# A change to a kernel

A Trainium2 kernel in raw Bass. Each change is traced through the code before it is run; then its result is given, and at the end why.

## The inputs

From the reference program:

~~~python
kernel_name = 'mk_adaln_d2_jaxref_r8_89d2e4'
~~~

The reference program's inputs, by name, type and shape:

~~~text
L0_attn_inputs: float32 [1, 2048, 128]
L0_attn_WQ: float32 [128, 128]
L0_attn_WK: float32 [128, 128]
L0_attn_WV: float32 [128, 128]
L0_ffn_Wr: float32 [128, 16]
L0_ffn_br: float32 [16]
L0_ffn_W1: float32 [16, 128, 512]
L0_ffn_b1: float32 [16, 512]
L0_ffn_W2: float32 [16, 512, 128]
L0_ffn_b2: float32 [16, 128]
L0_c: float32 [1, 128]
L0_wmod: float32 [128, 768]
L1_attn_W_qkvb: float32 [3088, 128]
L1_attn_W_o: float32 [128, 1024]
L1_attn_ln_g: float32 [128]
L1_attn_ln_b: float32 [128]
L1_ffn_gate_w: float32 [128, 16]
L1_ffn_gate_b: float32 [16]
L1_ffn_w1: float32 [16, 128, 176]
L1_ffn_b1: float32 [16, 176]
L1_ffn_w3: float32 [16, 128, 176]
L1_ffn_b3: float32 [16, 176]
L1_ffn_w2: float32 [16, 176, 128]
L1_ffn_b2: float32 [16, 128]
L1_ffn_sw1: float32 [128, 352]
L1_ffn_sb1: float32 [352]
L1_ffn_sw3: float32 [128, 352]
L1_ffn_sb3: float32 [352]
L1_ffn_sw2: float32 [352, 128]
L1_ffn_sb2: float32 [128]
L1_c: float32 [1, 128]
L1_wmod: float32 [128, 768]
~~~

## The kernel

This version passes the check below. Parts that the changes do not touch are left out, as marked.

~~~python
from contextlib import ExitStack
import concourse.bass as bass
from concourse import mybir
ALU = mybir.AluOpType
ACT = mybir.ActivationFunctionType
AX_X = mybir.AxisListType.X
F32 = mybir.dt.float32
BF16 = mybir.dt.bfloat16
I32 = mybir.dt.int32
U32 = mybir.dt.uint32
P = 128
EPS = 1e-5
def after(eng, sem, n):
    if isinstance(n, int) and n <= 0:
        return
    eng.wait_ge(sem, n)
def settle(eng, passed):
    eng.sem_inc(passed, 1)
def run_tiles(eng, n, unroll, work):
    deepest = max(lag for lag, _ in work)
    head = (-(-deepest // unroll) + 1) * unroll
    for s in range(head):
        for lag, stage in work:
            if 0 <= s - lag:
                stage(s - lag, (s - lag) % unroll, (s - lag) // unroll)
    with eng.Fori(head // unroll, n // unroll) as j:
        for u in range(unroll):
            for lag, stage in work:
                stage(unroll * j + (u - lag), (u - lag) % unroll, j + (u - lag) // unroll)
    for s in range(n, n + deepest):
        for lag, stage in work:
            if s - lag < n:
                stage(s - lag, (s - lag) % unroll, (s - lag) // unroll)
def build(nc, x, WQ, WK, WV, Wr0, br0, W1, b1, W2, b2, c01, wmod0, wmod1,
          WqkvbT, WoT, ln_g, ln_b, Wr1, br1, w1, b1e, w3, b3e, w2, b2e,
          sw1, sb1, sw3, sb3, sw2, sb2, out):
    T, D = x.shape
    NT = T // P
    E = Wr0.shape[1]
    H0 = W1.shape[2]
    C0 = H0 // P
    H1 = w1.shape[2]
    K1 = H1 // 2
# ... lines 44 to 51 left out
    TOPK = 2
    NB = 8
    SLOTS = -(-(TOPK * T // P + E - 1) // NB) * NB
# ... lines 55 to 63 left out
    with ExitStack() as ctx:
        def sb(name, shape, dt=F32):
            return ctx.enter_context(nc.sbuf_tensor(name, shape, dt))
        def sem(name):
            return ctx.enter_context(nc.semaphore(name))
# ... lines 69 to 72 left out
        W1s = big[:, 0:E * H0]
        W2s = big[:, E * H0:2 * E * H0]
        o13, o2, ob = 0, 2 * E * H1, 2 * E * H1 + 2 * E * D
        w13s = big[:, o13:o13 + 2 * E * H1]
        w2s = big[0:K1, o2:o2 + 2 * E * D]
        bias_big = sb("bias_big", [P, E * H0])
        b2B = sb("b2B", [P, E * D])
# ... lines 80 to 92 left out
        before = sb("before", [P, P], BF16)
# ... lines 94 to 104 left out
        gB = sb("gB", [P, 2, 2, D])
# ... lines 106 to 110 left out
        gates = sb("gates", [P, 2, NT, 2])
# ... lines 112 to 139 left out
        yg = [big[:, ob + 2 * D * b:ob + 2 * D * (b + 1)] for b in range(4)]
# ... lines 141 to 152 left out
        ld_w0, ld_w1, ld_l1 = sem("ld_experts0"), sem("ld_experts1"), sem("ld_layer1")
# ... lines 154 to 166 left out
                "normed": sem(name + "_normed"),
            }
        def ln_measure(dve, n, src, t, b):
            settle(dve, passed)
            dve.bn_stats(n["stats"][:, b % 2, :], src).then_inc(n["moments"], 1)
            dve.wait_ge(n["moments"], 2 * t + 1)
            settle(dve, passed)
            dve.bn_aggr(n["mv"][:, b, :], n["stats"][:, b % 2, :]).then_inc(n["moments"], 1)
        def ln_deviation(act, n, t, b):
            act.wait_ge(n["moments"], 2 * t + 2)
            act.activation(n["r"][:, b, 0:1], n["mv"][:, b, 1:2], ACT.Ln, bias=eps[:, :]).then_inc(n["rstd"], 1)
            act.wait_ge(n["rstd"], 2 * t + 1)
            act.activation(n["r"][:, b, 1:2], n["r"][:, b, 0:1], ACT.Exp, scale=-0.5).then_inc(n["rstd"], 1)
        def ln_scale(dve, n, src, t, b):
            dve.wait_ge(n["rstd"], 2 * t + 2)
            dve.tensor_scalar(n["xn"][b], src, n["mv"][:, b, 0:1], n["r"][:, b, 1:2],
                              ALU.subtract, ALU.mult).then_inc(n["normed"], 1)
        PICK, RANK, GATE = 10, 4, 4
# ... lines 185 to 206 left out
                "picked": sem(n + "picked"),
                "exps": sem(n + "exps"),
                "rank": sem(n + "rank"),
                "placed": sem(n + "placed"),
# ... lines 211 to 217 left out
        def pe_transpose(pe, r, t, b):
            pe.wait_ge(r["ln"]["normed"], t + 1)
            after(pe, r["h"], t)
            pe.transpose(r["xT_ps"], r["ln"]["xn"][b], ident[:, :]).then_inc(r["xT"], 1)
        def act_modulate(act, r, t, b):
            act.wait_ge(r["xT"], t + 1)
            after(act, r["logits"], t - 1)
            act.activation(r["hb"][:, b % 2, :], r["xT_ps"], ACT.Identity,
                           bias=r["ss"][0], scale=r["ss"][1]).then_inc(r["h"], 1)
        def pe_logits(pe, r, t, b):
            pe.wait_ge(r["h"], t + 1)
            pe.matmul(r["logits_ps"][:, b % 2, :], r["hb"][:, b % 2, :], Wr[:, r["layer"], :],
                      start=True, stop=True).then_inc(r["logits"], 1)
        def dve_pick(dve, r, t, b, q):
# ... lines 232 to 264 left out
        def act_exps(act, r, t, b, q):
            if b % 2 == 0:
                return
            h, g = b // 2, 2 * q + b // 2
            act.wait_ge(r["picked"], PICK * g + 7)
            after(act, r["gated"], GATE * (g - 1))
            act.activation(r["ex"][:, h, :], r["dx"][:, h, :], ACT.Exp).then_inc(r["exps"], 1)
        def pe_rank(pe, r, t, b, q):
            if b % 2 == 0:
                return
            h, g = b // 2, 2 * q + b // 2
            pe.wait_ge(r["picked"], PICK * (g + 1))
            after(pe, r["placed"], RANK * (g - 1) + 2)
            for i in range(2):
                o = r["rank_ps"][:, i, :]
                pe.matmul(o, before[:, :], r["pick"][:, h, i, :], start=True, stop=False)
                if i:
                    pe.matmul(o, ones[:, :], r["pick"][:, h, 0, :], start=False, stop=False)
                pe.matmul(o, ones[:, :], macc[:, r["layer"], 0, :], start=False, stop=False)
                last = pe.matmul(o, ones[:, :], macc[:, r["layer"], 1, :], start=False, stop=True)
            last.then_inc(r["rank"], 1)
        def dve_place(dve, r, t, b, q):
# ... lines 287 to 293 left out
            dve.tensor_tensor(macc[:, r["layer"], :, :], macc[:, r["layer"], :, :], r["pick"][:, h, :, :],
                              ALU.add).then_inc(r["placed"], 1)
# ... lines 296 to 308 left out
            dve.wait_ge(r["placed"], k + 4)
            dve.tensor_scalar(r["at"][:, h, :], r["pf"][:, h, :], 1.0, None, ALU.mult).then_inc(r["gated"], 1)
            dve.wait_ge(r["gated"], GATE * g + 2)
            dve.tensor_tensor(gates[:, r["layer"], bass.ds(t - 1, 2), :],
                              r["ex"][:, h, 2 * E:2 * E + 4].rearrange("p (i k) -> p i k", i=2),
                              r["se"][:, h, 1, :].unsqueeze(2).to_broadcast([P, 2, 2]),
                              ALU.mult).then_inc(r["gated"], 1)
        def pool_double(pool, r, t, b):
            pool.wait_ge(r["ln"]["normed"], t + 1)
            settle(pool, passed)
            pool.tensor_copy(rows[:, b, 1, 0:D], rows[:, b, 0, 0:D]).then_inc(r["doubled"], 1)
            pool.tensor_copy(rows[:, b, :, D:RW].rearrange("p k a -> p (k a)").bitcast(I32),
                             result_row[:, bass.ds(t, 1), :].rearrange("p a k -> p (a k)")).then_inc(r["doubled"], 1)
        def pool_send(pool, r, t, b, q):
            if b % 2 == 0:
                return
            h, g = b // 2, 2 * q + b // 2
            pool.wait_ge(r["gated"], GATE * g + 3)
            pool.wait_ge(r["doubled"], 2 * t + 2)
            settle(pool, passed)
            for i in range(2):
                for k in range(TOPK):
                    c = 2 * i + k
                    pool.indirect_dma_start(xs[r["layer"]], bass.IndirectOffsetOnAxis(r["at"][:, h, c:c + 1], 0),
                                            rows[:, b - 1 + i, k, :], None).then_inc(r["sent"][h], 16)
        outgoing = [rows[:, b, 0, 0:D] for b in range(4)]
        ln1, ln2, ln3, ln4, ln5 = (layer_norm(f"ln{k}", outgoing if k in (2, 5) else None) for k in range(1, 6))
        small = [bank[:, 6, 2 * E * i:2 * E * (i + 1)].rearrange("p (i e) -> p i e", i=2) for i in range(2)]
        router0 = router(0, ln2, (mcol[:, 0, 2:3], mcol[:, 0, 3:4]), *small,
                         bank[:, 5, 0:P])
        router1 = router(1, ln5, (mcol[:, 1, 2:3], mcol[:, 1, 3:4]), *small,
# ... lines 340 to 343 left out
        routers = [router0, router1]
# ... lines 345 to 353 left out
        e_x = [sem(f"e_x{b}") for b in range(NB)]
        e_y = [sem(f"e_y{b}") for b in range(NB)]
        e_xT, e_xTc, e_h, e_hb, e_hT, e_hTc, e_o, e_yo = (
            sem("e_xT"), sem("e_xTc"), sem("e_hidden"), sem("e_hb"), sem("e_hT"), sem("e_hTc"),
            sem("e_out"), sem("e_yo"))
        e_silu, e_act = sem("e_silu"), sem("e_act")
        d_x = sem("d_x")
        d_g = [sem(f"d_results{b}") for b in range(4)]
        w2_scaled, w2_steps = sem("w2_scaled"), sem("w2_steps")
        d_xT, d_h, d_q, d_k, d_v, d_b = sem("d_xT"), sem("d_h"), sem("d_q"), sem("d_k"), sem("d_v"), sem("d_beta")
        DS = 9
        d_eb = sem("d_exp_beta")
        d_e, d_f, d_qk, d_sum = sem("d_exp"), sem("d_feature"), sem("d_qk"), sem("d_sums")
# ... lines 367 to 369 left out
        g_x, g_st = sem("g_x"), sem("g_stored")
        g_g = [sem(f"g_results{b}") for b in range(4)]
        def zero_rows(eng, l, first, count):
            eng.wait_ge(t_ready, l + 1)
            with eng.Fori(0, count // 4) as j:
                n = [eng.value_load(tbl[0:1, bass.ds(4 * j + (first + i + 2 * P), 1)], min_val=0, max_val=T)
                     for i in range(4)]
# ... lines 377 to 382 stand in the diff
            return xres[:, bass.ds(t * D, D)]
        block = ctx.enter_context(nc.Block())
        @block.sync
        def _(sp):
            sp.dma_start(cT[:, :], c01).then_inc(ld_c, 16)
            sp.dma_start(xres[:, :].rearrange("p (t d) -> p t d", d=D),
                         x.rearrange("(t p) d -> p t d", p=P)).then_inc(ld_x, 16)
            sp.dma_start(wmod[:, 0, :], wmod0).then_inc(ld_c, 16)
            sp.dma_start(wmod[:, 1, :], wmod1).then_inc(ld_c, 16)
            for k, w in enumerate((WQ, WK, WV)):
                sp.dma_start(Wa[:, k, :], w).then_inc(ld_attn, 16)
            for k, (w, b) in enumerate(((Wr0, br0), (Wr1, br1))):
                sp.dma_start(Wr[:, k, :], w).then_inc(ld_router, 16)
                sp.dma_start(brB[:, k, :], all_row(b, E)).then_inc(ld_router, 16)
            sp.dma_start(W1s.rearrange("p (e h) -> p e h", e=E), W1.rearrange("e d h -> d e h")).then_inc(ld_w0, 16)
            sp.dma_start(W2s.rearrange("p (e c d) -> p e c d", e=E, c=C0),
                         W2.rearrange("e (c p) d -> p e c d", p=P)).then_inc(ld_w0, 16)
            sp.dma_start(bias_big[:, :], all_row(b1.rearrange("e h -> (e h)"), E * H0)).then_inc(ld_w0, 16)
            sp.dma_start(b2B[:, :], all_row(b2.rearrange("e d -> (e d)"), E * D)).then_inc(ld_w0, 16)
            sp.dma_start(Wqkvb[:, :], WqkvbT).then_inc(ld_l1, 16)
            sp.dma_start(Wo[:, :, :], WoT.rearrange("(c p) d -> p c d", p=P)).then_inc(ld_l1, 16)
            for k, w in enumerate((ln_g, ln_b)):
                sp.dma_start(lnB[:, k, :], all_row(w, D)).then_inc(ld_l1, 16)
            for k, (w, b) in enumerate(((sw1, sb1), (sw3, sb3))):
                sp.dma_start(sw13[:, k, :], w).then_inc(ld_l1, 16)
                for c, (a, m) in enumerate(SC):
                    sp.dma_start(sb13[0:m, k, c:c + 1], b[a:a + m].rearrange("(p a) -> p a", a=1)).then_inc(ld_l1, 16)
            for c, (a, m) in enumerate(SC):
                sp.dma_start(sw2s[0:m, c, :], sw2[a:a + m, :]).then_inc(ld_l1, 16)
            sp.dma_start(sb2r[:, :], sb2.rearrange("(a n) -> a n", a=1)).then_inc(ld_l1, 16)
            sp.wait_ge(s_consts, 2)
            for l in range(2):
# ... lines 415 to 421 stand in the diff
                def load(t, b, q):
                    row = sp.value_load(tbl[0:1, bass.ds(t, 1)], min_val=0, max_val=ROWS - P)
                    if l or not (isinstance(t, int) and t < NB):
                        sp.wait_ge(e_xT, l * SLOTS + t - NB + 1)
                        settle(sp, passed)
                        sp.wait_ge(e_y[b], 16 * (l * (SLOTS // NB) + q))
                        settle(sp, passed)
                    sp.dma_start(xg[b], xs[l][bass.ds(row, P), :]).then_inc(e_x[b], 16)
# ... lines 430 to 435 stand in the diff
                        settle(sp, passed)
                    sp.dma_start(yg[b], ys[l].rearrange("(n k) d -> n (k d)", k=TOPK)[bass.ds(t * P, P), :]
                                 ).then_inc((d_g, g_g)[l][b], 16)
                    if l and (not isinstance(t, int) or t >= 3):
                        put(t - 3)
                def put(t):
# ... lines 442 to 448 stand in the diff
            sp.wait_ge(g_st, 16 * NT)
        @block.gpsimd
        def _(pool):
# ... lines 452 to 460 left out
            pool.iota(result_row[:, :, :], [[TOPK * P, NT], [1, TOPK]], base=0, channel_multiplier=TOPK)
# ... lines 462 to 482 left out
            def window(t, b, q):
# ... lines 484 to 486 left out
                pool.tensor_copy(hwin[:, b, :], hT[:, bass.ds(t * P, P)]).then_inc(a_win, 1)
            run_tiles(pool, NT, 2, [(2, window)])
            pool.wait_ge(a_kv, NT - 1)
            pool.tensor_copy(hwin[:, 0, 0:2 * BAND], hT[:, T:T + 2 * BAND]).then_inc(a_win, 1)
            def scale_w2(t, b, q):
# ... lines 492 to 501 stand in the diff
                    settle(pool, passed)
                    pool.indirect_dma_start(ys[l], bass.IndirectOffsetOnAxis(xg[b][:, D:RW].bitcast(I32), 0), yo[b], None,
                                            bounds_check=TOPK * T - 1, oob_is_err=False).then_inc(e_y[b], 16)
                return stage
            run_tiles(pool, SLOTS, NB, [(4, scatter_results(0))])
            def product(t, b, q):
                pool.wait_ge(d_f, 2 * t + 2)
                pool.tensor_tensor(rf[:, 0:HD], ef[:, 0:HD], ef[:, HD:2 * HD], ALU.mult).then_inc(d_qk, 1)
            def residual(t, b, q):
                pool.wait_ge(ln4["normed"], t + 1)
                pool.tensor_tensor(ya[b], ln4["xn"][b], lnG[:, 0, :], ALU.mult).then_inc(d_y, 1)
                pool.wait_ge(d_y, 3 * t + 1)
# ... lines 514 to 523 stand in the diff
            run_tiles(pool, SLOTS, NB, [(4, scatter_results(1))])
        @block.scalar
        def _(act):
            act.preload_act_table_set("natural_log_exp_and_others")
            act.wait_ge(ld_c, 48)
            act.activation(sc[:, 0, :], cT[:, :], ACT.Exp, scale=-1.0).then_inc(s_silu_act, 1)
            act.wait_ge(s_consts, 3)
            act.wait_ge(s_mod_ready, 1)
            def hidden(t, b, q):
                act.wait_ge(a_xT, t + 1)
                act.activation(hT[:, bass.ds(t * P + BAND, P)], bank[:, b, 0:P], ACT.Identity,
                               bias=mcol[:, 0, 0:1], scale=mcol[:, 0, 1:2],
                               accum_out=hsum[:, bass.ds(t, 1)]).then_inc(a_h, 1)
            def keys(t, b, q):
                act.wait_ge(a_kv, t + 1)
                act.copy(kT[:, bass.ds(t * P + BAND, P)], bank[:, 2 + b, 0:P]).then_inc(a_k, 1)
# ... lines 540 to 556 left out
            run_tiles(act, NT, 4, [(0, queries), (4, lambda t, b, q: act_modulate(act, router0, t, b)), (1, exps),
                                   (2, probs), (3, lambda t, b, q: ln_deviation(act, ln2, t, b)),
                                   (4, lambda t, b, q: act_exps(act, router0, t, b, q))])
            def tokens(l, scale_shift):
                def stage(t, b, q):
                    act.wait_ge(e_xT, l * SLOTS + t + 1)
                    after(act, e_h, l * SLOTS + t - 1)
                    act.activation(xgT[b % 2], bank[:, ends[b % 2], 0:P], ACT.Identity,
                                   bias=scale_shift[0], scale=scale_shift[1]).then_inc(e_xTc, 1)
                return stage
            def relu(t, b, q):
                act.wait_ge(e_hT, t + 1)
                after(act, e_o, t - 1)
# ... lines 570 to 593 stand in the diff
                                   ACT.Relu, scale=-1.0).then_inc(d_e, 1)
# ... lines 595 to 600 stand in the diff
                act.wait_ge(d_eb, 3 * t + 2)
                after(act, d_sum, DS * (t - 1) + 7)
                act.activation(eb[:, 2:4, :], eb[:, 0:2, :], ACT.Exp, scale=-1.0).then_inc(d_eb, 1)
            def values_turned(t, b, q):
                after(act, d_o, t)
                for k in range(2):
                    act.wait_ge(d_vT, 2 * t + k + 1)
                    act.copy(vT[:, k * 512:(k + 1) * 512], bank[:, 4 + k, :]).then_inc(d_vTc, 1)
            def keep(t, b, q):
# ... lines 610 to 621 stand in the diff
                    act.wait_ge(f_h, 2 * (len(SC) * t + c) + 1)
                    after(act, f_g, len(SC) * t)
                    act.activation(shT[c][0:m, :], bank[0:m, c, :], ACT.Silu,
                                   bias=sb13[0:m, 0, c:c + 1]).then_inc(f_a, 1)
            run_tiles(act, T // 512, 1, [(0, shared_silu)])
            def silu(t, b, q):
                act.wait_ge(e_hb, SLOTS + t + 1)
                act.wait_ge(e_hT, SLOTS + t - 1)
                act.activation(act1[b % 2], hb[b % 2][:, 0:H1], ACT.Silu).then_inc(e_silu, 1)
            def act_turned(t, b, q):
                act.wait_ge(e_hT, SLOTS + t + 1)
                act.wait_ge(e_o, SLOTS + t - 1)
                act.copy(hbT[b % 2][0:K1, 0:2 * P], bank[0:K1, 3 + b % 2, 0:2 * P]).then_inc(e_hTc, 1)
            run_tiles(act, SLOTS, NB, [(2, silu), (3, act_turned), (0, tokens(1, router1["ss"]))])
        @block.vector
        def _(dve):
            steps = [0]
            def link(ins):
                steps[0] += 1
                ins.then_inc(s_silu, 1)
                dve.wait_ge(s_silu, steps[0])
# ... lines 643 to 646 left out
            dve.tensor_copy(siluB[:, :, :], sc[:, 3, :].unsqueeze(2).to_broadcast([P, 2, P])).then_inc(s_mod_used, 1)
# ... lines 648 to 660 left out
            dve.tensor_tensor(Wa[:, 2, :], Wa[:, 2, :], gB[:, 0, 0, :], ALU.mult).then_inc(s_mod_ready, 1)
            dve.wait_ge(ld_x, 16)
            dve.wait_ge(s_consts, 3)
            def values(t, b, q):
                dve.wait_ge(a_kv, t + 1)
                dve.tensor_copy(V[:, bass.ds(t * D, D)], bank[:, 4 + b, 0:D]).then_inc(a_v, 1)
            run_tiles(dve, NT, 2, [(1, lambda t, b, q: ln_scale(dve, ln1, xt(t), t, b)), (4, values),
                                   (0, lambda t, b, q: ln_measure(dve, ln1, xt(t), t, b))])
            dve.wait_ge(a_kv, NT + 1)
            dve.tensor_copy(V[0:2 * BAND, NT * D:(NT + 1) * D], bank[0:2 * BAND, 4, 0:D]).then_inc(a_v, 1)
            dve.wait_ge(a_h, NT)
            dve.reduce_sum(st6[:, 0, 0:1], hsum[:, :], AX_X).then_inc(a_hs, 1)
            dve.wait_ge(a_hs, 1)
            dve.tensor_copy(hsumB[:, :], st6[:, 0, 0:1].to_broadcast([P, P])).then_inc(a_hs, 1)
# ... lines 675 to 677 left out
            def masked(t, b, q):
# ... lines 679 to 681 left out
                dve.tensor_tensor_reduce(sm[:, b % 2, :], bank[:, 1 + b % 2, 0:WIN], band[:, :],
                                         float(D) ** -0.5, 0.0, ALU.mult, ALU.max, st6[:, 0, b:b + 1]).then_inc(b_sm, 1)
                dve.wait_ge(b_sm, t + 1)
                dve.tensor_scalar(st6[:, 1, b:b + 1], st6[:, 0, b:b + 1], -1.0, None, ALU.mult).then_inc(b_nm, 1)
            def excess(t, b, q):
# ... lines 687 to 689 left out
                dve.scalar_tensor_tensor(st6[:, 4, b:b + 1], st6[:, 3, b:b + 1], float(T - WIN), st6[:, 2, b:b + 1],
                                         ALU.mult, ALU.add).then_inc(b_pp, 1)
                dve.wait_ge(b_pp, 3 * t + 2)
                dve.reciprocal(st6[:, 5, b:b + 1], st6[:, 4, b:b + 1]).then_inc(b_pp, 1)
            def attended(t, b, q):
                dve.wait_ge(b_o, t + 1)
                dve.wait_ge(b_pp, 3 * t + 3)
                dve.scalar_tensor_tensor(ao[:, :], vtot[:, :], st6[:, 3, b:b + 1], bank[:, 4, 0:D],
                                         ALU.mult, ALU.add).then_inc(b_ao, 1)
                dve.wait_ge(b_ao, t + 1)
                dve.scalar_tensor_tensor(xt(t), ao[:, :], st6[:, 5, b:b + 1], xt(t), ALU.mult, ALU.add).then_inc(b_x, 1)
            def measure2(t, b, q):
                dve.wait_ge(b_x, t + 1)
                ln_measure(dve, ln2, xt(t), t, b)
            def norm2(t, b, q):
                wait_rows_sent(dve, router0, t, b)
                ln_scale(dve, ln2, xt(t), t, b)
            run_tiles(dve, NT, 4, [(4, norm2), (2, excess), (1, masked), (3, attended),
                                   (4, lambda t, b, q: dve_pick(dve, router0, t, b, q)), (3, measure2),
                                   (4, lambda t, b, q: dve_place(dve, router0, t, b, q))])
            link(dve.tensor_tensor(b2B[:, :].rearrange("p (e d) -> p e d", e=E), b2B[:, :].rearrange("p (e d) -> p e d", e=E),
                                   gB[:, 0, 1, :].unsqueeze(1).to_broadcast([P, E, D]), ALU.mult))
            def slot_table(l):
                r = routers[l]
                k0 = 11 * l
                def step(k, ins):
                    ins.then_inc(t_dve, 1)
                    dve.wait_ge(t_dve, k0 + k)
                dve.wait_ge(t_cnt, l + 1)
                step(1, dve.tensor_scalar(tiles_int[:, 0, :], bank[0:E, 0, 0:P], float(P - 1), None, ALU.add))
# ... lines 720 to 724 left out
                step(6, dve.tensor_tensor(cumt[:, 2, :], cumt[:, 0, :], cumt[:, 1, :], ALU.mult))
                step(7, dve.reduce_sum(sl[:, 0:1], cumt[:, 1, :], AX_X))
                step(8, dve.reduce_max(sl[:, 1:2], cumt[:, 2, :], AX_X))
                step(9, dve.tensor_scalar(sl[:, 2:3], sl[:, 1:2], slot_id[:, :], -float(P), ALU.subtract, ALU.mult))
# ... lines 729 to 737 left out
            def biased(l, width):
                def stage(t, b, q):
                    e = expert_of(dve, t)
                    dve.wait_ge(e_h, l * SLOTS + t + 1)
                    after(dve, e_hT, t - 1) if l == 0 else after(dve, e_act, t - 1)
                    dve.tensor_tensor(hb[b % 2][:, 0:width], bank[:, 1 + b % 2, 0:width],
                                      bias_big[:, bass.ds(e * width, width)], ALU.add).then_inc(e_hb, 1)
                return stage
            def result(l):
                def stage(t, b, q):
                    e = expert_of(dve, t)
                    dve.wait_ge(e_o, l * SLOTS + t + 1)
                    if l or not (isinstance(t, int) and t < NB):
                        dve.wait_ge(e_y[b], 16 * (l * (SLOTS // NB) + q))
                    dve.tensor_tensor(yo[b], bank[:, 5 + b % 2, 0:D], b2B[:, bass.ds(e * D, D)],
                                      ALU.add).then_inc(e_yo, 1)
                return stage
            dve.wait_ge(ld_w0, 64)
            run_tiles(dve, SLOTS, NB, [(1, biased(0, H0)), (3, result(0))])
            dve.wait_ge(ld_l1, 16 * (4 + 2 * (1 + len(SC)) + len(SC) + 1))
            for k in range(2):
                link(dve.tensor_tensor(lnG[:, k, :], lnB[:, k, :], gB[:, 1, 0, :], ALU.mult))
# ... lines 760 to 774 stand in the diff
                    dve.scalar_tensor_tensor(ef[:, k * HD:(k + 1) * HD],
                                             bank[:, 2 * k:2 * k + 2, :].rearrange("p a n -> p (a n)"), 0.0,
                                             ef[:, k * HD:(k + 1) * HD], ALU.max, ALU.add).then_inc(d_f, 1)
                return stage
            def feature_sums(t, b, q):
                dve.wait_ge(d_f, 2 * t + 2)
                dve.reduce_sum(qk_sums[:, :, :], ef.rearrange("p (k h d) -> p k h d", k=2, h=NH), AX_X).then_inc(d_sum, 1)
            def coefficients(t, b, q):
# ... lines 783 to 786 left out
                dve.tensor_tensor(sums[:, 1, :], qk_sums[:, 0, :], qk_sums[:, 1, :], ALU.mult).then_inc(d_sum, 1)
# ... lines 788 to 794 left out
                dve.scalar_tensor_tensor(sums[:, 4, :], sums[:, 0, :], float(DH) ** -0.5, sums[:, 3, :],
                                         ALU.mult, ALU.mult).then_inc(d_sum, 1)
                dve.wait_ge(d_sum, k0 + 6)
                dve.tensor_tensor(sums[:, 5, :], sums[:, 4, :], eb[:, 2, :], ALU.mult).then_inc(d_sum, 1)
            def weighted(t, b, q):
                k0 = DS * t
                dve.wait_ge(d_sum, k0 + 7)
                dve.wait_ge(d_v, t + 1)
                after(dve, d_vT, 2 * t)
                for k in range(2):
                    n = NH // 2
                    dve.tensor_tensor(vc[:, k * 512:(k + 1) * 512].rearrange("p (h d) -> p h d", h=n),
                                      bank[:, 4 + k, :].rearrange("p (h d) -> p h d", h=n),
                                      sums[:, 5, k * n:(k + 1) * n].unsqueeze(2).to_broadcast([P, n, DH]),
                                      ALU.mult).then_inc(d_sum, 1)
            def measure4(t, b, q):
                dve.wait_ge(d_o, t + 1)
                ln_measure(dve, ln4, attn1, t, b)
            def scale4(t, b, q):
                after(dve, d_y, 3 * (t - 2) + 1)
                ln_scale(dve, ln4, attn1, t, b)
            def measure5(t, b, q):
                dve.wait_ge(d_y, 3 * t + 3)
                ln_measure(dve, ln5, xt(t), t, b)
            def norm5(t, b, q):
# ... lines 820 to 830 stand in the diff
                    dve.wait_ge(f_h, 2 * (len(SC) * t + c) + 2)
                    dve.wait_ge(f_a, len(SC) * t + c + 1)
                    after(dve, f_o, t)
                    dve.scalar_tensor_tensor(shT[len(SC) + c][0:m, :], bank[0:m, 3 + c, :], sb13[0:m, 1, c:c + 1],
                                             shT[c][0:m, :], ALU.add, ALU.mult).then_inc(f_g, 1)
                dve.wait_ge(f_o, t + 1)
                xi = xres[:, bass.ds(t * 512, 512)]
                dve.tensor_tensor(xi, xi, bank[:, 6, :], ALU.add).then_inc(f_x, 1)
            run_tiles(dve, T // 512, 1, [(0, shared)])
# ... lines 840 to 850 stand in the diff
            pe.wait_ge(ld_c, 48)
            for l in range(2):
                for k in range(2):
# ... lines 854 to 863 left out
            def turn(t, b, q):
                pe.wait_ge(ln1["normed"], t + 1)
# ... lines 866 to 875 left out
            pe.wait_ge(a_win, NT + 1)
            pe.wait_ge(a_v, NT - 1)
# ... lines 878 to 881 left out
            pe.wait_ge(a_k, NT)
            pe.wait_ge(a_v, NT + 1)
# ... lines 884 to 910 left out
            def slot_counts(l):
                r = routers[l]
                pe.wait_ge(r["placed"], RANK * (NT // 2))
# ... lines 914 to 927 left out
            def slot_turn(l):
                def stage(t, b, q):
                    pe.wait_ge(e_x[b], 16 * (l * (SLOTS // NB) + q + 1))
                    after(pe, e_xTc, l * SLOTS + t - 1)
                    pe.transpose(bank[:, ends[b % 2], 0:P], xg[b][:, 0:D], ident[:, :]).then_inc(e_xT, 1)
                return stage
            def slot_hidden(l, w, width):
                def stage(t, b, q):
                    e = expert_of(t)
                    pe.wait_ge(e_xTc, l * SLOTS + t + 1)
                    after(pe, e_hb, l * SLOTS + t - 1)
                    pe.matmul(bank[:, 1 + b % 2, 0:width], xgT[b % 2], w[:, bass.ds(e * width, width)],
                              start=True, stop=True).then_inc(e_h, 1)
                return stage
            def slot_turn_hidden(t, b, q):
# ... lines 943 to 947 left out
            def slot_out(t, b, q):
                e = expert_of(t)
                pe.wait_ge(e_hTc, t + 1)
                after(pe, e_yo, t - 1)
                for c in range(C0):
                    last = pe.matmul(bank[:, 5 + b % 2, 0:D], hbT[b % 2][:, c * P:(c + 1) * P],
                                     W2s[:, bass.ds(e * H0 + c * D, D)], start=(c == 0), stop=(c == C0 - 1))
# ... lines 955 to 962 stand in the diff
                pe.wait_ge(ln3["normed"], t + 1)
                after(pe, d_h, t)
                after(pe, d_eb, 3 * t)
                pe.transpose(turned1, ln3["xn"][b], ident[:, :]).then_inc(d_xT, 1)
            def project(k, s):
                def stage(t, b, q):
                    pe.wait_ge(d_h, t + 1)
                    after(pe, d_f, 2 * (t - 1) + k + 1) if k < 2 else after(pe, d_vTc, 2 * t)
                    for i in range(2):
                        last = pe.matmul(bank[:, 2 * k + i, :], h3T[b], Wqkvb[:, k * HD + i * 512:k * HD + (i + 1) * 512],
                                         start=True, stop=True)
                    last.then_inc(s, 1)
                return stage
            def project_beta(t, b, q):
                pe.matmul(beta, h3T[b], Wqkvb[:, 3 * HD:3 * HD + NH], start=True, stop=True).then_inc(d_b, 1)
            def turn_values(t, b, q):
                pe.wait_ge(d_sum, DS * (t + 1))
                for k in range(2):
                    for c in range(4):
                        last = pe.transpose(bank[:, 4 + k, c * P:(c + 1) * P], vc[:, (4 * k + c) * P:(4 * k + c + 1) * P],
                                            ident[:, :])
# ... lines 984 to 1001 stand in the diff
                for c, (a, m) in enumerate(SC):
                    after(pe, f_g, len(SC) * t)
                    for k in range(2):
                        pe.matmul(bank[0:m, 3 * k + c, :], sw13[:, k, a:a + m], hT[:, bass.ds(t * 512, 512)],
                                  start=True, stop=True).then_inc(f_h, 1)
            def shared_out(t, b, q):
                pe.wait_ge(f_g, len(SC) * (t + 1))
                after(pe, f_x, t)
                for i in range(4):
                    o = bank[:, 6, i * D:(i + 1) * D]
                    pe.matmul(o, onerow[:, :], sb2r[:, :], start=True, stop=False)
                    for c, (a, m) in enumerate(SC):
# ... lines 1014 to 1018 left out
            def slot_turn_act(t, b, q):
                pe.wait_ge(e_act, t + 1)
                after(pe, e_hTc, SLOTS + t - 1)
                for c in range(2):
                    last = pe.transpose(bank[0:K1, 3 + b % 2, c * P:(c + 1) * P], act1[b % 2][:, c * K1:(c + 1) * K1],
                                        ident[:, :])
                last.then_inc(e_hT, 1)
            def slot_out1(t, b, q):
                e = expert_of(t)
                pe.wait_ge(e_hTc, SLOTS + t + 1)
                after(pe, e_yo, SLOTS + t - 1)
                for c in range(2):
# ... lines 1031 to 1040 stand in the diff
    from concourse.bass_utils import run_bass_kernel_spmd
    a = {k: np.ascontiguousarray(v) for k, v in inputs.items()}
    T, D = a["L0_attn_inputs"].shape[1:]
# ... lines 1044 to 1070 left out
~~~

## The check

Each version is built for the chip and then run in the instruction-level simulator with its race detector on. The run must end, and the outputs must be finite and agree with the reference within bounds. A version can fail by a data race, a semaphore race, a deadlock, NaN or inf, wrong values, a read of memory that it has not written, or a refusal by the build. The simulator fills memory that was never written with NaN and refuses most reads of bytes that still belong to an earlier tile.

## Change 1, to the kernel above

~~~diff
--- before.py
+++ after.py
@@ -377,6 +377,16 @@
                 for i in range(4):
                     eng.dma_start(xs[l][bass.ds(4 * REGION * j + n[i] + (first + i) * REGION, P), :],
                                   zeros[:, :]).then_inc(z_sent, 16)
+        def combine(eng, layer, gathered, signal, k):
+            def stage(t, b, q):
+                if k == 0:
+                    eng.wait_ge(gathered[b], 16 * (q + 1))
+                else:
+                    eng.wait_ge(signal, 2 * t + 1)
+                g = gates[:, layer, bass.ds(t, 1), :].rearrange("p a k -> p (a k)")
+                eng.scalar_tensor_tensor(xt(t), yg[b][:, k * D:(k + 1) * D], g[:, k:k + 1], xt(t),
+                                         ALU.mult, ALU.add).then_inc(signal, 1)
+            return stage
         def all_row(ap, n):
             return ap.rearrange("(a n) -> a n", a=1).to_broadcast([P, n])
         def xt(t):
@@ -415,7 +425,7 @@
                 sp.dma_start(xs[l][DUMMY:ROWS, :].rearrange("(k p) d -> p k d", p=P),
                              zeros[:, :].unsqueeze(1).to_broadcast([P, SPARE, RW])).then_inc(z_sent, 16)
             for l in range(2):
-                zero_rows(sp, l, 0, E // 2)
+                zero_rows(sp, l, 0, (E // 2, E)[l])
                 sp.wait_ge(z_sent, 32 + 16 * E * (l + 1))
                 for h in range(2):
                     sp.wait_ge(routers[l]["sent"][h], 16 * NT)
@@ -430,6 +440,18 @@
                 run_tiles(sp, SLOTS, NB, [(0, load)])
                 for b in range(NB):
                     sp.wait_ge(e_y[b], 16 * (l + 1) * (SLOTS // NB))
+                def weights1(t, b, q):
+                    e = bass.ds(t, 1)
+                    w13v = w13s.rearrange("p (e k h) -> p e k h", e=E, k=2)
+                    bv = bias_big[:, 0:2 * E * H1].rearrange("p (e k h) -> p e k h", e=E, k=2)
+                    for k, (w, bias) in enumerate(((w1, b1e), (w3, b3e))):
+                        sp.dma_start(w13v[:, e, k, :], w[e, :, :].rearrange("e d h -> d e h")).then_inc(ld_w1, 16)
+                        sp.dma_start(bv[:, e, k, :], bias[e, :].rearrange("(a e) h -> a e h", a=1)
+                                     .to_broadcast([P, 1, H1])).then_inc(ld_w1, 16)
+                    sp.dma_start(w2s.rearrange("p (e c d) -> p e c d", e=E, c=2)[:, e, :, :],
+                                 w2[e, :, :].rearrange("e (c p) d -> p e c d", p=K1)).then_inc(ld_w1, 16)
+                    sp.dma_start(b2B[:, :].rearrange("p (e d) -> p e d", e=E)[:, e, :],
+                                 b2e[e, :].rearrange("(a e) d -> a e d", a=1).to_broadcast([P, 1, D])).then_inc(ld_w1, 16)
                 def results(t, b, q):
                     if not (isinstance(t, int) and t < 4):
                         sp.wait_ge((d_x, g_x)[l], 2 * (t - 3))
@@ -442,7 +464,12 @@
                     sp.wait_ge(g_x, 2 * t + 2)
                     settle(sp, passed)
                     sp.dma_start(out[bass.ds(t * P, P), :], xt(t)).then_inc(g_st, 16)
-                run_tiles(sp, NT, 4, [(0, results)])
+                if l == 0:
+                    sp.wait_ge(e_o, SLOTS)
+                    sp.wait_ge(e_yo, SLOTS)
+                    run_tiles(sp, NT, 4, [(0, results), (2, weights1)])
+                else:
+                    run_tiles(sp, NT, 4, [(0, results)])
                 if l:
                     for t in range(NT - 3, NT):
                         put(t)
@@ -492,10 +519,10 @@
                 w = W2s[:, bass.ds(t * H0, H0)].rearrange("p (c d) -> p c d", c=C0)
                 pool.tensor_tensor(w, w, gB[:, 0, 1, :].unsqueeze(1).to_broadcast([P, C0, D]),
                                    ALU.mult).then_inc(w2_scaled, 1)
-            assert E == NT
+            run_tiles(pool, NT, 4, [(4, lambda t, b, q: pool_double(pool, router0, t, b)),
+                                    (4, lambda t, b, q: pool_send(pool, router0, t, b, q))])
             pool.wait_ge(ld_w0, 64)
-            run_tiles(pool, NT, 4, [(4, lambda t, b, q: pool_double(pool, router0, t, b)), (0, scale_w2),
-                                    (4, lambda t, b, q: pool_send(pool, router0, t, b, q))])
+            run_tiles(pool, E, 4, [(0, scale_w2)])
             def scatter_results(l):
                 def stage(t, b, q):
                     pool.wait_ge(e_yo, l * SLOTS + t + 1)
@@ -514,10 +541,10 @@
                 pool.tensor_tensor(ya[b], ya[b], lnG[:, 1, :], ALU.add).then_inc(d_y, 1)
                 pool.wait_ge(d_y, 3 * t + 2)
                 pool.tensor_tensor(xt(t), xt(t), ya[b], ALU.add).then_inc(d_y, 1)
-            run_tiles(pool, NT, 4, [(4, residual), (2, product),
-                                    (5, lambda t, b, q: pool_double(pool, router1, t, b)),
-                                    (5, lambda t, b, q: pool_send(pool, router1, t, b, q))])
-            pool.wait_ge(ld_w1, 96)
+            run_tiles(pool, NT, 4, [(7, lambda t, b, q: pool_send(pool, router1, t, b, q)),
+                                    (5, lambda t, b, q: pool_double(pool, router1, t, b)), (2, product), (3, residual),
+                                    (0, combine(pool, 0, d_g, d_x, 0)), (0, combine(pool, 0, d_g, d_x, 1))])
+            pool.wait_ge(ld_w1, 96 * E)
             w = w2s.rearrange("p (e d) -> p e d", d=D)
             pool.tensor_tensor(w, w, gB[0:K1, 1, 1, :].unsqueeze(1).to_broadcast([K1, 2 * E, D]),
                                ALU.mult).then_inc(w2_scaled, 1)
@@ -570,24 +597,13 @@
                 act.activation(hbT[b % 2], bank[:, 3 + b % 2, :], ACT.Relu).then_inc(e_hTc, 1)
             zero_rows(act, 0, E // 2, E // 2)
             run_tiles(act, SLOTS, NB, [(2, relu), (0, tokens(0, router0["ss"]))])
-            act.wait_ge(e_o, SLOTS)
-            act.wait_ge(e_yo, SLOTS)
-            w13v = w13s.rearrange("p (e k h) -> p e k h", e=E, k=2)
-            bv = bias_big[:, 0:2 * E * H1].rearrange("p (e k h) -> p e k h", e=E, k=2)
-            for k, (w, b) in enumerate(((w1, b1e), (w3, b3e))):
-                act.dma_start(w13v[:, :, k, :], w.rearrange("e d h -> d e h")).then_inc(ld_w1, 16)
-                act.dma_start(bv[:, :, k, :], b.rearrange("(a e) h -> a e h", a=1)
-                              .to_broadcast([P, E, H1])).then_inc(ld_w1, 16)
-            act.dma_start(w2s.rearrange("p (e c d) -> p e c d", e=E, c=2),
-                          w2.rearrange("e (c p) d -> p e c d", p=K1)).then_inc(ld_w1, 16)
-            act.dma_start(b2B[:, :], all_row(b2e.rearrange("e d -> (e d)"), E * D)).then_inc(ld_w1, 16)
             def hidden1(t, b, q):
                 act.wait_ge(d_xT, t + 1)
                 after(act, d_o, t - 3)
                 act.activation(h3T[b], turned1, ACT.Identity,
                                bias=mcol[:, 1, 0:1], scale=mcol[:, 1, 1:2]).then_inc(d_h, 1)
-            def feature_parts(t, b, q):
-                for k, (ready, bk) in enumerate(((d_q, 0), (d_k, 2))):
+            def feature_parts(k, ready, bk):
+                def stage(t, b, q):
                     act.wait_ge(ready, t + 1)
                     after(act, d_sum, DS * (t - 1) + 2)
                     act.activation(rf[:, k * HD:(k + 1) * HD], bank[:, bk:bk + 2, :].rearrange("p a n -> p (a n)"),
@@ -595,6 +611,8 @@
                     act.wait_ge(d_e, 4 * t + 2 * k + 1)
                     act.activation(ef[:, k * HD:(k + 1) * HD], rf[:, k * HD:(k + 1) * HD], ACT.Exp,
                                    scale=-1.0).then_inc(d_e, 1)
+                return stage
+            def beta_parts(t, b, q):
                 act.wait_ge(d_b, t + 1)
                 act.activation(eb[:, 0, :], beta, ACT.Relu, scale=-1.0).then_inc(d_eb, 1)
                 act.activation(eb[:, 1, :], beta, ACT.Abs).then_inc(d_eb, 1)
@@ -610,12 +628,11 @@
                 act.wait_ge(router1["h"], t + 1)
                 act.copy(hT[:, bass.ds(t * P, P)], router1["hb"][:, b % 2, :]).then_inc(f_in, 1)
             run_tiles(act, NT, 4, [
-                (3, values_turned), (1, lambda t, b, q: ln_deviation(act, ln3, t, b)),
-                (4, lambda t, b, q: ln_deviation(act, ln5, t, b)), (2, feature_parts),
-                (5, lambda t, b, q: act_modulate(act, router1, t, b)), (5, keep), (1, hidden1),
-                (5, lambda t, b, q: act_exps(act, router1, t, b, q)),
-                (3, lambda t, b, q: ln_deviation(act, ln4, t, b))])
-            zero_rows(act, 1, E // 2, E // 2)
+                (2, feature_parts(0, d_q, 0)), (4, lambda t, b, q: ln_deviation(act, ln5, t, b)),
+                (1, lambda t, b, q: ln_deviation(act, ln3, t, b)), (3, values_turned),
+                (2, feature_parts(1, d_k, 2)), (2, beta_parts), (3, lambda t, b, q: ln_deviation(act, ln4, t, b)),
+                (6, lambda t, b, q: act_exps(act, router1, t, b, q)), (1, hidden1),
+                (5, lambda t, b, q: act_modulate(act, router1, t, b)), (5, keep)])
             act.preload_act_table_set("silu_and_others")
             def shared_silu(t, b, q):
                 for c, (a, m) in enumerate(SC):
@@ -760,15 +777,9 @@
             for c, (a, m) in enumerate(SC):
                 link(dve.tensor_tensor(sw2s[0:m, c, :], sw2s[0:m, c, :], gB[0:m, 1, 1, :], ALU.mult))
             link(dve.tensor_tensor(sb2r[:, :], sb2r[:, :], gB[0:1, 1, 1, :], ALU.mult))
-            def combine(layer, gathered, signal):
-                def stage(t, b, q):
-                    dve.wait_ge(gathered[b], 16 * (q + 1))
-                    g = gates[:, layer, bass.ds(t, 1), :].rearrange("p a k -> p (a k)")
-                    for k in range(TOPK):
-                        dve.scalar_tensor_tensor(xt(t), yg[b][:, k * D:(k + 1) * D], g[:, k:k + 1], xt(t),
-                                                 ALU.mult, ALU.add).then_inc(signal, 1)
-                        dve.wait_ge(signal, 2 * t + k + 1)
-                return stage
+            def measure3(t, b, q):
+                dve.wait_ge(d_x, 2 * t + 2)
+                ln_measure(dve, ln3, xt(t), t, b)
             def feature(k):
                 def stage(t, b, q):
                     dve.wait_ge(d_e, 4 * t + 2 * k + 2)
@@ -820,11 +831,10 @@
                 wait_rows_sent(dve, router1, t, b)
                 ln_scale(dve, ln5, xt(t), t, b)
             run_tiles(dve, NT, 4, [
-                (5, norm5), (1, combine(0, d_g, d_x)), (1, lambda t, b, q: ln_measure(dve, ln3, xt(t), t, b)),
-                (4, measure5), (2, feature(0)), (1, lambda t, b, q: ln_scale(dve, ln3, xt(t), t, b)),
-                (2, feature(1)), (2, feature_sums),
-                (5, lambda t, b, q: dve_pick(dve, router1, t, b, q)), (2, coefficients),
-                (5, lambda t, b, q: dve_place(dve, router1, t, b, q)), (2, weighted), (3, measure4), (3, scale4)])
+                (4, measure5), (1, measure3), (7, lambda t, b, q: dve_place(dve, router1, t, b, q)),
+                (6, lambda t, b, q: dve_pick(dve, router1, t, b, q)), (5, norm5), (2, feature(0)),
+                (1, lambda t, b, q: ln_scale(dve, ln3, xt(t), t, b)), (2, feature(1)), (2, feature_sums),
+                (3, measure4), (2, coefficients), (3, scale4), (2, weighted)])
             slot_table(1)
             def shared(t, b, q):
                 for c, (a, m) in enumerate(SC):
@@ -840,11 +850,11 @@
             def gated(t, b, q):
                 dve.wait_ge(e_silu, t + 1)
                 dve.tensor_tensor(act1[b % 2], act1[b % 2], hb[b % 2][:, H1:2 * H1], ALU.mult).then_inc(e_act, 1)
-            dve.wait_ge(ld_w1, 96)
+            dve.wait_ge(ld_w1, 96 * E)
             link(dve.tensor_tensor(b2B[:, :].rearrange("p (e d) -> p e d", e=E), b2B[:, :].rearrange("p (e d) -> p e d", e=E),
                                    gB[:, 1, 1, :].unsqueeze(1).to_broadcast([P, E, D]), ALU.mult))
             run_tiles(dve, SLOTS, NB, [(1, biased(1, 2 * H1)), (2, gated), (4, result(1))])
-            run_tiles(dve, NT, 4, [(0, combine(1, g_g, g_x))])
+            run_tiles(dve, NT, 4, [(0, combine(dve, 1, g_g, g_x, 0)), (0, combine(dve, 1, g_g, g_x, 1))])
         @block.tensor
         def _(pe):
             pe.wait_ge(s_mod_used, 1)
@@ -955,8 +965,8 @@
                 last.then_inc(e_o, 1)
             pe.wait_ge(ld_w0, 64)
             pe.wait_ge(w2_scaled, E)
-            run_tiles(pe, SLOTS, NB, [(1, slot_hidden(0, W1s, H0)), (2, slot_turn_hidden), (3, slot_out),
-                                      (0, slot_turn(0))])
+            run_tiles(pe, SLOTS, NB, [(1, slot_hidden(0, W1s, H0)), (0, slot_turn(0)), (2, slot_turn_hidden),
+                                      (3, slot_out)])
             pe.wait_ge(e_yo, SLOTS)
             pe.wait_ge(ld_l1, 16 * (4 + 2 * (1 + len(SC)) + len(SC) + 1))
             def turn1(t, b, q):
@@ -984,18 +994,23 @@
                     last.then_inc(d_vT, 1)
             def attn_out(t, b, q):
                 pe.wait_ge(d_vTc, 2 * t + 2)
-                if b % 2 == 1 and not (isinstance(t, int) and t < 3):
-                    pe.wait_ge(router1["placed"], RANK * (2 * q + (b - 3) // 2) + 1)
+                if b % 2 == 0:
+                    if not (isinstance(t, int) and t < 4):
+                        pe.wait_ge(router1["picked"], PICK * (2 * q + b // 2 - 2) + 1)
+                elif not (isinstance(t, int) and t < 5):
+                    pe.wait_ge(router1["placed"], RANK * (2 * q + (b - 5) // 2) + 1)
                 pe.matmul(attn1, h3T[b], ident[:, :], start=True, stop=False)
                 for c in range(HD // P):
                     last = pe.matmul(attn1, vT[:, c * P:(c + 1) * P], Wo[:, c, :],
                                      start=False, stop=(c == HD // P - 1))
                 last.then_inc(d_o, 1)
-            run_tiles(pe, NT, 4, [(3, turn_values), (2, project(0, d_q)),
-                                  (5, lambda t, b, q: pe_transpose(pe, router1, t, b)), (2, project(1, d_k)),
-                                  (2, project_beta), (5, lambda t, b, q: pe_logits(pe, router1, t, b)), (1, turn1),
-                                  (2, project(2, d_v)), (5, lambda t, b, q: pe_rank(pe, router1, t, b, q)),
-                                  (3, attn_out)])
+            def router_turn1(t, b, q):
+                pe.wait_ge(ln4["normed"], min(t + 3, NT) if isinstance(t, int) else t + 3)
+                pe_transpose(pe, router1, t, b)
+            run_tiles(pe, NT, 4, [(2, project(0, d_q)), (3, turn_values), (2, project(1, d_k)), (3, attn_out),
+                                  (2, project(2, d_v)), (2, project_beta), (1, turn1), (5, router_turn1),
+                                  (5, lambda t, b, q: pe_logits(pe, router1, t, b)),
+                                  (6, lambda t, b, q: pe_rank(pe, router1, t, b, q))])
             slot_counts(1)
             pe.wait_ge(f_in, NT)
             def shared_hidden(t, b, q):
@@ -1031,10 +1046,10 @@
                     last = pe.matmul(bank[:, 5 + b % 2, 0:D], hbT[b % 2][0:K1, c * P:(c + 1) * P],
                                      w2s[:, bass.ds(e * 2 * D + c * D, D)], start=(c == 0), stop=(c == 1))
                 last.then_inc(e_o, 1)
-            pe.wait_ge(ld_w1, 96)
+            pe.wait_ge(ld_w1, 96 * E)
             pe.wait_ge(w2_scaled, E + 1)
-            run_tiles(pe, SLOTS, NB, [(1, slot_hidden(1, w13s, 2 * H1)), (3, slot_turn_act), (4, slot_out1),
-                                      (0, slot_turn(1))])
+            run_tiles(pe, SLOTS, NB, [(1, slot_hidden(1, w13s, 2 * H1)), (0, slot_turn(1)), (3, slot_turn_act),
+                                      (4, slot_out1)])
 def kernel(**inputs):
     import numpy as np
     import concourse.bacc as bacc
~~~

### Trace

1. The diff, in order.
   - `combine` becomes a shared builder with one stage per k.
   - SP zeroes all E regions for layer 1 and ACT's zeroing there goes.
   - `weights1` on SP loads layer-1 weights per expert into `big`, `bias_big` and `b2B`, on `ld_w1`. ACT's loads go and the waits become `96 * E`.
   - `scale_w2` gets its own loop, and the assert goes.
   - Pool's layer-1 loop takes both combines, with residual at lag 3 and send at lag 7.
   - ACT splits `feature_parts` and reorders.
   - DVE gets `measure3`, pick at lag 6 and place at lag 7.
   - PE slot loops are reordered. PE's layer-1 loop gets new `attn_out` waits, `router_turn1` and rank at lag 6.

2. Zeroing. SP waits for `32 + 16 * E * (l + 1)`. Layer 0 sends E/2 from SP and E/2 from ACT. Layer 1 sends E from SP, through `(E // 2, E)[l]`. The totals match, and `t_ready` still gates both.

3. Weights. Six DMAs per trip give 96, and NT trips give 96*NT against a wait of 96*E. The removed `assert E == NT` held in the passing version, so the counts agree.
   Could a DMA overwrite layer-0 weights in use? SP has `sp.wait_ge(e_o, SLOTS)` and `sp.wait_ge(e_yo, SLOTS)` first. The former ends the reads of W1s and W2s, the latter those of `bias_big` and `b2B`. `yg` starts at `ob = 2*E*H1 + 2*E*D`, past `w13s` and `w2s`. Shapes: `[P,1,H1]` from `[1,d,H1]`, `[K1,1,2,D]`, `[P,1,D]`; each side agrees.

4. Combine on Pool. Operands `xt`, `yg`, `gates` are all SBUF, so the Trainium skill's PSUM page (GpSimd cannot touch PSUM) is kept. k=1 waits `signal >= 2t+1`, so it follows k=0, as the skill's GPSIMD page wants of dependent Pool instructions across cores.
   Are the gates written? They come from `dve_place` in layer 0, and `scatter_results(0)` on Pool has waited `e_yo`, incremented later by DVE. `measure3` waits `2t+2`. `results(t)` waits `d_x >= 2(t-3)`, so `yg[b]` of t-4 has been read. For t=4 that is 2, tile 0 finished.
   Residual re-reads `xt(t)` after `ln4["normed"]`, itself downstream of `d_x`.

5. Does the layer-1 pipeline deadlock? Take trip s.
   - Pool: send(s-7) needs place(s-7), DVE trip s; double(s-5) needs norm5(s-5); product(s-2) needs features(s-2); residual(s-3) needs scale4(s-3); combine(s) is last. Nothing DVE does in trip s needs combine(s), since measure3(s-1) needs trip s-1.
   - DVE: measure5(s-4) needs residual(s-4), Pool trip s-1; place(s-7) needs rank and exps, trip s-1; pick(s-6) needs logits(s-6), trip s-1; norm5(s-5), for an even tile, needs send of the pair ending t-3, Pool trip t+4 = s-1.
   - PE: proj0(s-2) needs hidden1, ACT trip s-1; turn_values(s-3) needs weighted(s-3), DVE trip s-1; proj2(s-2) needs values_turned(s-3), ACT trip s, behind fp0 and two deviations that need only early DVE stages. turn1 needs beta(s-2), whose project_beta stands before it. router_turn1(s-5) needs scale4(s-3), reached after attn_out(s-3) and beta, both earlier on PE.
   - ACT: values_turned needs attn_out(s-4), trip s-1; exps(s-6) needs pick(s-6).
   No cycle appears.

6. The `attn_out` waits. For t=4 the wait is picked >= 1 (group 0, tile 1, picked at trip 7, and attn_out(4) is also trip 7). For t=5 it is placed >= 1 (group 0, placed at trip 8, the same trip). For t=7: q=1, b=3, (3-5)//2 = -1, group 1, place(3) at trip 10 = 7+3. Each waits for the DVE read belonging to its own trip, and pick and place stand ahead of `measure4`.

7. Logits in bank 6 against DVE. router_turn1(s-5) waits `ln4["normed"] >= s-2`, scale4(s-3), which follows pick and place on DVE. In the tail, s=NT+3, the min gives NT, already met. `pe_transpose` still waits norm5(NT-2), which follows pick(NT-3) on DVE. At s=NT+4 norm5(NT-1) follows place(NT-3). Held there too.

8. Does router_turn1(s-5) now collide with hidden1(s-1)? turn1(s-1) now precedes it, and ACT may still read `turned1` while PE writes router 1's `xT_ps`. The waits on `ln4`, `ln5` and `h` do not cover hidden1(s-1). The skill's PSUM page makes a shared bank × quadrant an error. The banks of `turned1` and of router 1's `xT_ps` stand in left-out lines, so this remains open. Guarding the transpose itself with the attn1 reads would suit an `xT_ps` beside attn1 in another bank, but the printed lines do not decide.

9. Buffers under the new lags. `hidden1` waits `d_o >= t-3`, four h3T slots. Rank g waits placed `RANK*(g-1)+2`, so macc is current. exps waits gated of g-2 for `ex[h]`. Rows are guarded by `wait_rows_sent`. `d_e` order stays fp0 then fp1, so 4t+1 to 4t+4 hold. scale3(s-1) follows feature0(s-2), after turn1(s-2).

10. Slot loops on PE. slot_turn(s) waits `e_xTc >= s-1`, tokens(s-2), ACT trip s-2. relu(s-2) needs slot_turn_hidden(s-2), later in PE trip s, which needs DVE biased output. Layer 1: act_turned(s-3) needs slot_turn_act(s-3), after slot_turn(s), which needs tokens(s-2). No loop forms.

11. `scale_w2` over E, unroll 4, lag 0: head 4, then E/4 blocks; E increments, as PE expects. Lag 7 gives head 12, as lag 5 did, so the head does not grow.

12. Weighing. The riskiest accesses are the transpose of step 8, unresolved by printed lines, and the same-trip waits of `attn_out`, closed by DVE's order. Everything traceable is matched, so a pass is forecast, with a bank conflict as the main alternative.

Verdict before the run: it passes the check (chance of passing: 66 in 100).

### Result

The version was refused by the build.

~~~text
ValueError: I-1930: Engine Pool is invalid for TensorScalarPtr instruction. Must be DVE. A scalar_tensor_tensor runs only on the Vector engine (DVE), and the compiler refuses the program. Use nc.vector.scalar_tensor_tensor
  line 477, in build: @block.gpsimd
  line 544, in _: run_tiles(pool, NT, 4, [(7, lambda t, b, q: pool_send(pool, router1, t, b, q)),
  line 25, in run_tiles: stage(s - lag, (s - lag) % unroll, (s - lag) // unroll)
  line 387, in stage: eng.scalar_tensor_tensor(xt(t), yg[b][:, k * D:(k + 1) * D], g[:, k:k + 1], xt(t),
~~~

## Trying a fix

The message refuses a `scalar_tensor_tensor` issued on Pool: that instruction runs only on DVE. The refused call is at line 387, in the stage of the new shared `combine`. Line 544 reaches it, where the change put `combine(pool, 0, d_g, d_x, 0)` and its k=1 twin into Pool's layer-1 loop. Step 4 checked memories and ordering, but not whether the engine has the instruction.

A repair that keeps the whole combine on Pool has to form gate times row and add it to `xt(t)` with instructions Pool has, and keep `d_x` at two increments a tile. Pool's `scale_w2` already uses `tensor_tensor` with a broadcast operand. Two such instructions per k do the work; the add reads the product, so a semaphore of its own orders them. Moving the combine back to DVE would undo the change. The DVE call is legal; no other printed Pool line has this instruction.

~~~diff
--- before.py
+++ after.py
@@ -359,4 +359,5 @@
         e_silu, e_act = sem("e_silu"), sem("e_act")
         d_x = sem("d_x")
+        d_weighed = sem("d_weighed")
         d_g = [sem(f"d_results{b}") for b in range(4)]
         w2_scaled, w2_steps = sem("w2_scaled"), sem("w2_steps")
@@ -378,5 +379,5 @@
                     eng.dma_start(xs[l][bass.ds(4 * REGION * j + n[i] + (first + i) * REGION, P), :],
                                   zeros[:, :]).then_inc(z_sent, 16)
-        def combine(eng, layer, gathered, signal, k):
+        def combine(eng, layer, gathered, signal, k, weighed=None):
             def stage(t, b, q):
                 if k == 0:
@@ -385,6 +386,11 @@
                     eng.wait_ge(signal, 2 * t + 1)
                 g = gates[:, layer, bass.ds(t, 1), :].rearrange("p a k -> p (a k)")
-                eng.scalar_tensor_tensor(xt(t), yg[b][:, k * D:(k + 1) * D], g[:, k:k + 1], xt(t),
-                                         ALU.mult, ALU.add).then_inc(signal, 1)
+                y = yg[b][:, k * D:(k + 1) * D]
+                if weighed is None:
+                    eng.scalar_tensor_tensor(xt(t), y, g[:, k:k + 1], xt(t), ALU.mult, ALU.add).then_inc(signal, 1)
+                else:
+                    eng.tensor_tensor(y, y, g[:, k:k + 1].to_broadcast([P, D]), ALU.mult).then_inc(weighed, 1)
+                    eng.wait_ge(weighed, 2 * t + k + 1)
+                    eng.tensor_tensor(xt(t), xt(t), y, ALU.add).then_inc(signal, 1)
             return stage
         def all_row(ap, n):
@@ -544,5 +550,6 @@
             run_tiles(pool, NT, 4, [(7, lambda t, b, q: pool_send(pool, router1, t, b, q)),
                                     (5, lambda t, b, q: pool_double(pool, router1, t, b)), (2, product), (3, residual),
-                                    (0, combine(pool, 0, d_g, d_x, 0)), (0, combine(pool, 0, d_g, d_x, 1))])
+                                    (0, combine(pool, 0, d_g, d_x, 0, d_weighed)),
+                                    (0, combine(pool, 0, d_g, d_x, 1, d_weighed))])
             pool.wait_ge(ld_w1, 96 * E)
             w = w2s.rearrange("p (e d) -> p e d", d=D)
~~~

Pool now issues only `tensor_tensor` here. `d_weighed` reaches 2t+k+1 at each product, `d_x` still reaches 2t+2 after both adds, and SP reloads `yg[b]` only after that, so the in-place product is safe. One more semaphore is taken. The refusal came before any run, so a second fault may show: the trace's step 8 left open whether `turned1` and router 1's `xT_ps` share a bank. That keeps the odds moderate. Chance of passing: 57 in 100.

The patched version failed with a data race.

~~~text
RaceCondition: Single-core race (core 0)
READ(b2B) without proper synchronization with prior op WRITE(b2B) that updates ld_experts0 to 64, but this READ only waited on ld_experts0 >= 0. The prior op is SDMA packets on HWDGE queue of SP (qSPDynamicHW) engines 0,1,2,3,4,5,6,7,8,9,10,11,12,13,14,15 (#13 on engine 0).
Prior Instruction I-66 :  SP DMACopy out=[dt.float32@b2B_set:[[2048, 128], [1, 2048]]] in=[dt.float32@in_b2_set:[[0, 128], [1, 2048]]] queue=qSPDynamicHW mode=Copy oob_is_err=True cce_op=AluOpType.bypass single_packet=False ant_dge_precooked=True  update:S[ld_experts0]+=16
Current Instruction I-5120 : DVE TensorTensor out=[dt.float32@b2B_set:[[2048, 128], [1, 2048]]] in=[dt.float32@b2B_set:[[2048, 128], [1, 2048]], dt.float32@gB_set+128:[[512, 128], [0, 16], [1, 128]]] op=AluOpType.mult  update:S[silu_steps]++1
~~~

### A second try, on top of the first

The refusal is gone: the build now passes, and the run shows another fault of change 1 that it hid. SP's I-66 writes `b2B` from `b2` and raises `ld_experts0`, which is `ld_w0`, to 64. DVE's I-5120 multiplies `b2B` by `gB`, having waited only for 0. DVE's own `dve.wait_ge(ld_w0, 64)` stands later, before its slot loop. Formerly Pool waited for 64 before the loop with `pool_send`, so DVE's waits on sent rows, likely those of `wait_rows_sent`, carried that order. The change moved Pool's wait behind that loop.

DVE has to wait for 64 before the multiply. Putting it there leaves Pool's separate `scale_w2` loop as the change wants. PE's slot loop and `scale_w2` have waits of their own, and `biased` follows DVE's.

~~~diff
--- before.py
+++ after.py
@@ -732,4 +732,5 @@
                                    (4, lambda t, b, q: dve_pick(dve, router0, t, b, q)), (3, measure2),
                                    (4, lambda t, b, q: dve_place(dve, router0, t, b, q))])
+            dve.wait_ge(ld_w0, 64)
             link(dve.tensor_tensor(b2B[:, :].rearrange("p (e d) -> p e d", e=E), b2B[:, :].rearrange("p (e d) -> p e d", e=E),
                                    gB[:, 0, 1, :].unsqueeze(1).to_broadcast([P, E, D]), ALU.mult))
~~~

The four loads on `ld_w0` give 64 and are issued early by SP with no wait before them, so the new wait cannot deadlock and orders the multiply after all of them. The later wait for the same count stays harmless. What remains is the layer-1 pipeline, not yet seen to run: the bank question of step 8, and the first use of the in-place products on Pool. Either could still show, so the odds stay near even. Chance of passing: 56 in 100.

The patched version passed the check.

The run confirms the pair: Pool's `tensor_tensor` form builds, the wait before DVE's multiply ends the race on `b2B`, and the outputs agree. Both faults are cured; the version was not run on a chip. Pool keeps the combine and its separate `scale_w2` loop. Given up is one fused instruction per k. DVE's later `dve.wait_ge(ld_w0, 64)` is now redundant.

## Why change 1 failed

Two rules decide the case. The first comes from the build's message: `scalar_tensor_tensor` runs only on DVE. Before the change the `dve.` prefix in `combine` kept to it, and the same builder given `dve` for layer 1 is still legal.

The second is the rule of the Trainium skill's DMA page: a DMA's data is there once its full completion count has arrived. Whoever reads the data is safe behind a wait for that count, of its own or through another engine that has waited. DVE's multiply of `b2B` was likely protected through Pool's wait and the signals of the sent rows, which is an order that no line at the multiply states. The body of `wait_rows_sent` is left out, so the printed lines do not show that path in full.

On a chip. The build refuses this version, so no program exists and nothing reaches a chip.

The trace in hindsight. Step 4 went wrong. It checked that `xt`, `yg` and `gates` are all SBUF and treated that as enough for Pool. Whether Pool may run the instruction at all was assumed. The printed code gave a cue: every other `scalar_tensor_tensor`, in `excess`, `attended`, `feature`, `coefficients` and `shared`, is issued by `dve`, while Pool's printed compute is `iota`, `tensor_copy` and `tensor_tensor`. That pattern does not prove the rule, but it marks the moved call as the one without precedent.

The second fault lay in the lines of step 11. It counted the increments of `scale_w2` in its own loop and did not ask who relied on `pool.wait_ge(ld_w0, 64)` standing before the sends. Step 3 looked at `b2B` only for the layer-1 loads.

Step 12 named the transpose and the `attn_out` waits as riskiest and left both faults out.

Step 11 also has a slip: for lag 0, `head` is 4 and `Fori(head // unroll, n // unroll)` runs from 1, so E/4 - 1 blocks follow the head, not E/4; the total of E increments stands. Step 8's open question about `turned1` and `xT_ps` named no proven fault: the patched version leaves `router_turn1` alone and passes the check.

To carry over. When a stage is made engine-generic and handed to another engine, check each instruction against what that engine may issue, as well as where its operands lie. When a wait moves later, look also for other engines that were ordered only through it.
